# A change to a kernel

A Trainium2 kernel in raw Bass. Each change is traced through the code before it is run; then its result is given, and at the end why.

## The inputs

From the reference program:

~~~python
kernel_name = 'mk_vit_tower_cls_d1_tok_img2048_r4_435e9f'
~~~

The reference program's inputs, by name, type and shape:

~~~text
x: float32 [8, 256, 64, 2]
cls_tok: float32 [1, 1, 512]
L0_tok_log_dt: float32 [256]
L0_tok_B_ri: float32 [256, 64, 2]
L0_tok_inv_A_real: float32 [256, 64]
L0_tok_A_imag: float32 [256, 64]
L0_attn_Wq: float32 [512, 512]
L0_attn_bq: float32 [512]
L0_attn_Wk: float32 [512, 512]
L0_attn_bk: float32 [512]
L0_attn_Wv: float32 [512, 512]
L0_attn_bv: float32 [512]
L0_attn_Wo: float32 [512, 512]
L0_attn_bo: float32 [512]
L0_attn_spiral_weight: float32 [16]
L0_attn_helix_rotation: float32 [512]
L0_ffn_router_w: float32 [512, 8]
L0_ffn_router_b: float32 [8]
L0_ffn_expert_w: float32 [8, 512, 512]
L0_ffn_expert_b: float32 [8, 512]
L0_ffn_out_w: float32 [512, 512]
L0_ffn_out_b: float32 [512]
~~~

## The kernel

This version passes the check below. Parts that the changes do not touch are left out, as marked.

~~~python
from contextlib import ExitStack
import concourse.bass as bass
from concourse import mybir
F32 = mybir.dt.float32
F32R = mybir.dt.float32r
ALU = mybir.AluOpType
ACT = mybir.ActivationFunctionType
AX_X = mybir.AxisListType.X
P = 128
BANK = 512
EPS = 1e-5
TWO_PI_HI = 6.28125
TWO_PI_LO = 0.0019353071795864769
PI_SAFE = 3.1415925
ROUND_MAGIC = 12582912.0
def vit_tower_kernel(nc, x, cls_tok, log_dt, B_ri, inv_A_real, A_imag, Wq, bq, Wk, bk, Wv, bv, Wo, bo,
                     spiral, rot, router_w, router_b, expert_w, expert_b, out_w, out_b, out):
    NB, NH_SSM, NS, _ = x.shape
    D = Wq.shape[0]
    NHEAD = spiral.shape[0]
    DH = D // NHEAD
    NE = router_w.shape[1]
    KC = D // P
    HPC = P // DH
    HALVES = NH_SSM // P
    BODY = HALVES * P
    KEYS = BODY + 1
    KPAD = KEYS + 1
    S2 = 2 * NS
    NA = 8
    NBP = D // NA
    NLOW = NBP // 2
    PIECE = 8
    TILES = NB * HALVES
# ... lines 35 to 42 stand in the diff
        def sem(name):
            return whole.enter_context(nc.semaphore(name))
        ps = whole.enter_context(nc.psum_tensor("ps", [P, 8, BANK], F32))
        ident = sb(whole, "ident", [P, P])
        tok = sb(whole, "tok", [P, TILES + 1, D])
        attn = ExitStack()
        wqT_hi = sb(attn, "wqT_hi", [P, KC, D], F32R)
        wqT_lo = sb(attn, "wqT_lo", [P, KC, D], F32R)
        wkT_hi = sb(attn, "wkT_hi", [P, KC, D], F32R)
# ... lines 52 to 73 left out
        ring = sb(mk, "ring", [P, 2, 2, PIECE, 2, NS])
# ... lines 75 to 81 left out
        at = attn
# ... lines 83 to 105 left out
        negmax = sb(at, "negmax", [P, 4, HALVES])
        rowsum = sb(at, "rowsum", [P, 4, HALVES])
        rrec = sb(at, "rrec", [P, 4, HALVES])
        cstat = sb(at, "cstat", [NHEAD, 4])
        lnst = sb(at, "lnst", [P, HALVES, 6])
        lnmv = sb(at, "lnmv", [P, HALVES, 2])
        lnr = sb(at, "lnr", [P, 2, HALVES])
        mhalf = sb(at, "mhalf", [P, HALVES])
# ... lines 114 to 119 stand in the diff
        late.close()
        setup = ExitStack()
        w_raw2 = sb(setup, "w_raw2", [P, 2, KC, D])
        mask = sb(setup, "mask", [P, KC, P])
        vblk = sb(setup, "vblk", [P, KC, 32])
        bo_row = sb(setup, "bo_row", [1, D])
# ... lines 126 to 129 left out
        ffn = whole
        with ExitStack() as as_loaded:
            ew = sb(as_loaded, "ew", [P, NE, KC, D])
            rw = sb(as_loaded, "rw", [P, KC, NE])
# ... lines 134 to 162 stand in the diff
                  "d_par d_coef d_pow d_rl d_up d_lp d_wlo d_so d_rot d_ln d_x d_loT d_loqk d_max d_rc d_norm "
                  "d_scm d_scn d_ptc d_tck d_ot d_res d_qb d_wvlo d_vb d_u d_fin "
# ... lines 165 to 176 stand in the diff
        def _(sp):
            whole.enter_context(nc.allow_non_contiguous_dma(reason="a few hundred words of parameters"))
            sp.dma_start(ldt[:, :], log_dt.rearrange("(f p) -> p f", p=P)).then_inc(s["ld_par"], 16)
            sp.dma_start(iar[:, :, :], inv_A_real.rearrange("(f p) n -> p f n", p=P)).then_inc(s["ld_par"], 16)
            sp.dma_start(aim[:, :, :], A_imag.rearrange("(f p) n -> p f n", p=P)).then_inc(s["ld_par"], 16)
            sp.dma_start(b_in[:, :, :, :], B_ri.rearrange("(f p) n r -> p f n r", p=P)).then_inc(s["ld_par"], 16)
            sp.dma_start(x_in[:, :, :, :], x[:, 0:P].rearrange("c p n r -> p c n r")).then_inc(s["ld_x0"], 16)
            sp.dma_start(rcol[:, 0, :], rot.rearrange("(k p) -> p k", p=P)).then_inc(s["ld_rot"], 16)
# ... lines 185 to 188 left out
            sp.dma_start(q_bias[:, :], bq.rearrange("(k p) -> p k", p=P)).then_inc(s["ld_rot"], 16)
            sp.dma_start(k_bias[:, :], bk.rearrange("(k p) -> p k", p=P)).then_inc(s["ld_rot"], 16)
            sp.dma_start(w_raw[:, 0, :, :], Wq.rearrange("(o p) i -> p o i", p=P)).then_inc(s["ld_w0"], 16)
            sp.dma_start(w_raw[:, 1, :, :], Wk.rearrange("(o p) i -> p o i", p=P)).then_inc(s["ld_w1"], 16)
            sp.dma_start(bv_col[:, :], bv.rearrange("(k p) -> p k", p=P)).then_inc(s["ld_rot"], 16)
# ... lines 194 to 197 left out
            for hf in range(HALVES):
                for hb in range(NHB):
                    n = hf * NHB + hb
                    sp.wait_ge(s["a_so"], n + 1)
                    sp.dma_start(tok_dram[hf, :, hb * HB:(hb + 1) * HB, :],
                                 so[:, n % 2, :].rearrange("r (h b) -> r h b", h=HB)).then_inc(s_row[n % 2], 16)
                for row in s_row:
                    sp.wait_ge(row, 16 * NHB // 2 * (hf + 1))
                for hp in range(2):
                    for c in range(NB):
                        r0 = hp * 64 + c * NA
                        sp.dma_start(
                            tok[hp * 64:hp * 64 + 64, c * HALVES + hf, :].rearrange("h (a b) -> h a b", a=NA),
                            tok_dram[hf, r0:r0 + NA, :, :].rearrange("a h b -> h a b")).then_inc(s["m_tok"], 16)
            sp.wait_ge(s["t_mm"], HALVES * NHB)
            sp.wait_ge(s["m_tok"], 16 * 2 * NB * HALVES)
            sp.dma_start(w_raw2[:, 0, :, :], Wv.rearrange("(o p) i -> p o i", p=P)).then_inc(s["ld_wv"], 16)
            sp.dma_start(w_raw2[:, 1, :, :], Wo.rearrange("(o p) i -> p o i", p=P)).then_inc(s["ld_wv"], 16)
            sp.dma_start(bo_row[:, :], bo.rearrange("(a d) -> a d", a=1)).then_inc(s["ld_bo"], 16)
# ... lines 217 to 222 stand in the diff
            sp.wait_ge(s["d_fin"], 1)
            sp.dma_start(rw[:, :, :], router_w.rearrange("(k p) e -> p k e", p=P)
                         ).then_inc(s["ld_router"], 16)
            sp.dma_start(rb[:, :], router_b.rearrange("(a n) -> a n", a=1).broadcast_to([P, NE])
                         ).then_inc(s["ld_router"], 16)
            sp.dma_start(ob[:, :], out_b.rearrange("(a n) -> a n", a=1).broadcast_to([P, D])).then_inc(s["ld_bias"], 16)
            sp.dma_start(eb[:, :, :].rearrange("p e d -> p (e d)"),
                         expert_b.rearrange("e d -> (e d)").rearrange("(a n) -> a n", a=1).broadcast_to([P, NE * D])
# ... lines 231 to 237 stand in the diff
                    st = t % 2
                    sp.dma_start(out[t // 2, 1 + st * P:1 + st * P + P, :], tok[:, t, :]).then_inc(s["m_out"], 16)
                else:
                    sp.dma_start(out[:, 0, :], tok[0:NB, CLS, :]).then_inc(s["m_out"], 16)
            sp.wait_ge(s["m_out"], (TILES + 1) * 16)
        @block.gpsimd
        def _(pool):
            pool.memset(tok[:, CLS, :], 0.0).then_inc(s["c_cls"], 1)
            nc.gpsimd.memset(ident[:, :], 0.0).then_inc(s["c_ident"], 1)
            pool.wait_ge(s["c_ident"], 1)
            nc.gpsimd.affine_select(out=ident[:, :], in_=ident[:, :], compare_op=ALU.not_equal, fill=1.0, base=0,
                                    pattern=[[-1, P]], channel_multiplier=1).then_inc(s["c_ident"], 1)
            for hf in range(HALVES):
# ... lines 251 to 258 left out
                base = 6 * hf
# ... lines 260 to 262 left out
                pool.wait_ge(s["p_pow"], base + 2)
                pool.tensor_tensor(cr, cr, ctmp[:, :, :], ALU.subtract).then_inc(s["p_pow"], 1)
                pool.wait_ge(s["p_pow"], base + 3)
                pool.tensor_tensor(ctmp[:, :, :], xi, gr, ALU.mult).then_inc(s["p_pow"], 1)
                pool.tensor_tensor(cim, xr, gi, ALU.mult).then_inc(s["p_pow"], 1)
                pool.wait_ge(s["p_pow"], base + 5)
                pool.tensor_tensor(cim, cim, ctmp[:, :, :], ALU.add).then_inc(s["p_pow"], 1)
                pool.wait_ge(s["p_pow"], base + 6)
                pool.tensor_copy(ctmp[:, 0, 0:1], ident[:, 0:1]).then_inc(s["p_coef"], 1)
            pool.wait_ge(s["t_mm"], HALVES * NHB)
# ... lines 273 to 278 stand in the diff
            pool.memset(pclsT[:, :], 0.0).then_inc(s["c_fix"], 1)
            pool.memset(pccT[:, :], 0.0).then_inc(s["c_fix"], 1)
            pool.memset(e16[:, :], 0.0).then_inc(s["c_fix"], 1)
            pool.memset(u_sb[:, :], 0.0).then_inc(s["c_fix"], 1)
            pool.wait_ge(s["c_fix"], 6)
            pool.affine_select(out=mask[:, :, :], in_=mask[:, :, :], compare_op=ALU.is_ge, fill=0.0, base=0,
                               pattern=[[P, KC], [-DH, P]], channel_multiplier=1).then_inc(s["p_mask"], 1)
            for t, n in ((pclsT, BODY), (pccT, P)):
                pool.affine_select(out=t[:, :], in_=t[:, :], compare_op=ALU.not_equal, fill=1.0, base=-NHEAD,
                                   pattern=[[0, n]], channel_multiplier=1).then_inc(s["c_ones"], 1)
            pool.memset(e16[:, NHEAD:NHEAD + 1], 1.0).then_inc(s["c_ones"], 1)
            pool.wait_ge(s["p_mask"], 1)
            pool.affine_select(out=mask[:, :, :], in_=mask[:, :, :], compare_op=ALU.is_ge, fill=0.0, base=DH - 1,
                               pattern=[[-P, KC], [DH, P]], channel_multiplier=-1).then_inc(s["c_mask"], 1)
            def ln_pow(n):
                pool.wait_ge(s["d_ln"], n * 5 + 5)
                pool.tensor_tensor(lnr[:, 1, :], lnr[:, 0, :], mhalf[:, :], ALU.pow).then_inc(s["p_pow"], 1)
# ... lines 296 to 328 left out
            body(0, True, False)
            with pool.Fori(1, NB - 1) as c:
                body(c, False, False)
# ... lines 332 to 346 stand in the diff
            act.activation(prm[:, 0, :, :], iar[:, :, :], ACT.Exp).then_inc(s["a_exp"], 1)
            act.activation(dt2[:, 0, :], ldt[:, :], ACT.Exp).then_inc(s["a_exp"], 1)
            act.wait_ge(s["d_rot"], 2)
            act.activation(k_scale[:, :], rcol[:, 2, :], ACT.Sin).then_inc(s["a_sin"], 1)
            act.activation(rcol[:, 0, :], rcol[:, 3, :], ACT.Sin).then_inc(s["a_sin"], 1)
            def w_scale(raw, scale):
                for o in range(KC):
                    act.activation(raw[:, o, :], raw[:, o, :], ACT.Copy, scale=scale[:, o:o + 1]
                                   ).then_inc(s["a_wsc"], 1)
            def w_hi(dst, sem_hi, sem_t, n, bank0):
                for ic in range(KC):
                    act.wait_ge(s[sem_t], n * KC + ic + 1)
                    act.activation(dst[:, ic, :], ps[:, bank0 + ic, :], ACT.Copy).then_inc(s[sem_hi], 1)
# ... lines 360 to 366 left out
            def turned(n, dst, col):
# ... lines 368 to 370 left out
            for hf in range(HALVES):
                base = hf * 32
# ... lines 373 to 396 left out
            def hi_qk(c, m, first=False):
                ci, bank = m // 2, 6 + m % 2
                act.wait_ge(s["t_qk"], c * 2 * KC + m + 1)
                if m % 2 == 0:
                    for j in range(HPC):
                        rows = slice(j * DH, (j + 1) * DH)
                        e = act.activation(q_hi[rows, ci * HPC + j, :], ps[rows, bank, 0:BODY], ACT.Identity,
                                           bias=q_bias[rows, ci:ci + 1])
                    if first:
                        e = act.activation(qcls_hi[:, ci, :], ps[:, bank, BODY:KPAD], ACT.Identity,
                                           bias=q_bias[:, ci:ci + 1])
# ... lines 408 to 415 left out
            def exp_unit(c, j):
                act.wait_ge(s["d_max"], c * NHEAD + j + 1)
                for st in range(HALVES):
                    e = act.activation(prb[:, j % 4, st, 0:KEYS], ps[:, 2 * (j % 2) + st, 0:KEYS], ACT.Exp,
                                       bias=negmax[:, j % 4, st:st + 1], accum_out=rowsum[:, j % 4, st:st + 1])
# ... lines 421 to 431 left out
            def body(c, first, last):
                for j in range(NHEAD):
# ... lines 434 to 463 left out
                    if j == 1:
                        act.wait_ge(s["d_scm"], c + 1)
                        act.activation(pc[:, 0:KEYS], ps[0:NHEAD, 6, 0:KEYS], ACT.Exp, bias=cstat[:, 0:1],
                                       accum_out=cstat[:, 1:2]).then_inc(s["a_expc"], 1)
# ... lines 468 to 472 left out
            with act.Fori(1, NB - 1) as c:
# ... lines 474 to 476 left out
            keep_pt(last, NHEAD - 2)
            keep_pt(last, NHEAD - 1)
            hi_ot(last, 3)
# ... lines 480 to 524 stand in the diff
            def link(ins):
                n_par[0] += 1
                ins.then_inc(s["d_par"], 1)
                dve.wait_ge(s["d_par"], n_par[0])
            dve.wait_ge(s["ld_rot"], 16 * (4 + HPC))
            for i, (dst, shift) in enumerate(((2, 0.0), (3, 0.25))):
                t = prm[:, 7, 0, i * 16:i * 16 + KC]
                link(dve.tensor_scalar(t, rcol[:, 0, :], 1.0 / (TWO_PI_HI + TWO_PI_LO), shift, ALU.mult, ALU.add))
# ... lines 533 to 581 left out
            def step(ins):
                n_pow[0] += 1
                ins.then_inc(s["d_pow"], 1)
                dve.wait_ge(s["d_pow"], n_pow[0])
# ... lines 586 to 673 left out
            def lo_qk(c, m, first=False):
                ci, bank = m // 2, 6 + m % 2
# ... lines 676 to 679 left out
                if m % 2 == 0:
                    for j in range(HPC):
                        rows, h = slice(j * DH, (j + 1) * DH), ci * HPC + j
# ... lines 683 to 709 left out
            def top(c, j):
                dve.wait_ge(s["t_s"], c * NHEAD + j + 1)
                dve.tensor_reduce(negmax[:, j % 4, :], ps[:, 2 * (j % 2):2 * (j % 2) + 2, 0:KEYS], AX_X, ALU.max,
                                  negate=True).then_inc(s["d_max"], 1)
# ... lines 714 to 809 left out
            dve.tensor_tensor(oc_lo[:, :, 0:NB], ocls[:, :, :], oc_hi[:, :, 0:NB].bitcast(F32), ALU.subtract
                              ).then_inc(s["d_qb"], 1)
            residual(last, 0, 6)
            residual(last, 1, 7)
# ... lines 814 to 924 stand in the diff
            def w_turn(raw, sem_t, bank0):
                for ic in range(KC):
                    for o in range(KC):
                        mm = pe.transpose(ps[:, bank0 + ic, o * P:(o + 1) * P], raw[:, o, ic * P:(ic + 1) * P], ident[:, :])
# ... lines 929 to 934 left out
            def turn(n, parts):
                if n >= 4:
                    pe.wait_ge(s["a_tr"], n - 3)
                for k, part in enumerate(parts):
                    for q in range(4):
                        mm = pe.matmul(ps[:, n % 4, q * P:(q + 1) * P], part(q), ident[:, :], is_transpose=True,
                                       start=(k == 0 and q == 0), stop=(k == len(parts) - 1 and q == 3),
                                       skip_group_check=True)
                mm.then_inc(s["t_tr"], 1)
            for hf in range(HALVES):
                base = hf * 32
# ... lines 946 to 960 left out
                for hb in range(NHB):
# ... lines 962 to 964 left out
                    for i in range(HB):
                        for hp in range(2):
                            h = hp * 64 + hb * HB + i
                            bank = 4 + 2 * (n % 2) + i // 8
# ... lines 969 to 972 left out
            def split3(out_ap, lhs, rhs, start, stop, skip=False):
                (lh, ll), (rh, rl) = lhs, rhs
                for i, (a, b) in enumerate(((lh, rh), (ll, rh), (lh, rl))):
                    mm = pe.matmul(out_ap, a, b, start=start and i == 0, stop=stop and i == 2, skip_group_check=skip)
                return mm
# ... lines 978 to 1170 left out
            pe.matmul(ps[:, 6, :], pccT[:, :], u_sb[:, :], start=True, stop=False)
            for ic in range(KC):
                mm = split3(ps[:, 6, :], (oc_hi[:, ic, :], oc_lo[:, ic, :]), (woT_hi[:, ic, :], woT_lo[:, ic, :]),
# ... lines 1174 to 1229 stand in the diff
        'L0_ffn_expert_w', 'L0_ffn_expert_b', 'L0_ffn_out_w', 'L0_ffn_out_b']
_OUTS = [((8, 257, 512), 'float32')]
def kernel(**inputs):
# ... lines 1233 to 1249 left out
~~~

## The check

Each version is built for the chip and then run in the instruction-level simulator with its race detector on. The run must end, and the outputs must be finite and agree with the reference within bounds. A version can fail by a data race, a semaphore race, a deadlock, NaN or inf, wrong values, a read of memory that it has not written, or a refusal by the build. The simulator fills memory that was never written with NaN and refuses most reads of bytes that still belong to an earlier tile.

## Change 1, to the kernel above

~~~diff
--- before.py
+++ after.py
@@ -35,8 +35,15 @@
     CLS = TILES
     HB = 16
     NHB = P // 2 // HB
+    SEL = 2
+    NT = TILES + 1
+    COLS = NT * SEL
+    SLOTS = (SEL * NB * KEYS + NE * (P - 1)) // P
+    LOOPED = NT // 2
+    assert SLOTS % 4 == 0 and NT % 2 == 1
     QK_SLOT = {j: () for j in range(NHEAD)} | {9: (0,), 10: (1,), 11: (2,), 12: (3,), 13: (4,), 14: (5,), 15: (6, 7)}
     assert S2 == P and NBP * NA == D and NB * NA == 64 and HALVES == 2 and DH == 32
+    CHOSEN_STEP, ROUTE_STEPS = 11, 46
     with ExitStack() as whole:
         def sb(scope, name, shape, dt=F32):
             return scope.enter_context(nc.sbuf_tensor(name, shape, dt))
@@ -114,6 +121,7 @@
         ones = sb(at, "ones", [P, HALVES, HPC])
         qblk_hi = sb(at, "qblk_hi", [P, KC, P], F32R)
         qblk_lo = sb(at, "qblk_lo", [P, KC, P], F32R)
+        zero_row = sb(at, "zero_row", [P, D])
         late = ExitStack()
         prb = sb(late, "prb", [P, 4, HALVES, KPAD])
         pts = sb(late, "pts", [P, 8, HALVES, KPAD])
@@ -134,29 +142,43 @@
         ew_lo = sb(ffn, "ew_lo", [P, NE, KC, D], F32R)
         rw_lo = sb(ffn, "rw_lo", [P, KC, NE], F32R)
         ew_hi = sb(ffn, "ew_hi", [P, NE, KC, D], F32R)
-        ow = sb(ffn, "ow", [P, KC, D])
         rw_hi = sb(ffn, "rw_hi", [P, KC, NE], F32R)
         eb = sb(ffn, "eb", [P, NE, D])
         ob = sb(ffn, "ob", [P, D])
         rb = sb(ffn, "rb", [P, NE])
-        iota = sb(ffn, "iota", [P, NE])
-        xn = sb(ffn, "xn", [P, D])
-        xnT_hi = sb(ffn, "xnT_hi", [P, KC, P], F32R)
-        xnT_lo = sb(ffn, "xnT_lo", [P, KC, P], F32R)
-        act_out = sb(ffn, "act_out", [P, 2, D])
-        comb = sb(ffn, "comb", [P, D])
-        combT = sb(ffn, "combT", [P, KC, P])
-        st2 = sb(ffn, "st2", [P, 6])
-        mv2 = sb(ffn, "mv2", [P, 2])
-        rs2 = sb(ffn, "rs2", [P, 2])
-        mh2 = sb(ffn, "mh2", [P, 1])
-        lg = sb(ffn, "lg", [P, NE])
-        probs = sb(ffn, "probs", [P, NE])
-        rstat = sb(ffn, "rstat", [P, 4])
-        top8 = sb(ffn, "top8", [P, 8])
-        idx8 = sb(ffn, "idx8", [P, 8], mybir.dt.uint32)
-        idxf = sb(ffn, "idxf", [P, 2])
-        gates = sb(ffn, "gates", [P, 2, NE])
+        rows = sb(ffn, "rows", [P, 4, D])
+        mean_var = sb(ffn, "mean_var", [P, NT, 2])
+        rstd = sb(ffn, "rstd", [P, NT])
+        gates = sb(ffn, "gates", [P, NT, SEL])
+        slot_of = sb(ffn, "slot_of", [P, COLS], mybir.dt.uint32)
+        expert_of = sb(ffn, "expert_of", [P, SLOTS], mybir.dt.int32)
+        with ExitStack() as at_end:
+            combT = sb(at_end, "combT", [P, 2, KC, P])
+            comb = sb(at_end, "comb", [P, D])
+        xnT_hi = sb(ffn, "xnT_hi", [P, 2, KC, P], F32R)
+        xnT_lo = sb(ffn, "xnT_lo", [P, 2, KC, P], F32R)
+        with ExitStack() as at_end:
+            ow = sb(at_end, "ow", [P, KC, D])
+        rt = ffn
+        before = sb(rt, "before", [P, P])
+        all_one = sb(rt, "all_one", [P, P])
+        iota_e = sb(rt, "iota_e", [P, NE])
+        iota_s = sb(rt, "iota_s", [P, SLOTS])
+        valid = sb(rt, "valid", [P, 1])
+        spare = sb(rt, "spare", [P, 1])
+        mh2 = sb(rt, "mh2", [P, NT])
+        st2 = sb(rt, "st2", [P, NT, 6])
+        probs = sb(rt, "probs", [P, NT, NE])
+        rsum = sb(rt, "rsum", [P, 3, NT])
+        top8 = sb(rt, "top8", [P, NT, 8])
+        idx8 = sb(rt, "idx8", [P, NT, 8], mybir.dt.uint32)
+        idxf = sb(rt, "idxf", [P, NT, SEL])
+        chosen = sb(rt, "chosen", [P, COLS, NE])
+        cum = sb(rt, "cum", [P, 2, COLS, NE])
+        cnt = sb(rt, "cnt", [P, NE])
+        tile0 = sb(rt, "tile0", [P, NE + 1])
+        slotf = sb(rt, "slotf", [P, COLS])
+        reached = sb(rt, "reached", [P, SLOTS, NE])
         s = {}
         for n in ("c_cls c_zero ld_par ld_x0 ld_x1 ld_w0 ld_w1 ld_cls ld_rot ld_wv ld_bo c_ident c_ones c_fix c_mask "
                   "a_exp a_sin a_wsc a_whi a_tr a_so a_expc a_v a_hiT a_hiqk a_exps a_pt a_ot a_wvhi a_fin "
@@ -165,12 +187,26 @@
                   "p_coef p_pow p_pc p_ptc p_mask "
                   "t_w t_tr t_mm t_x t_qk t_v t_sc t_tc t_op t_s t_tp t_tck t_pv t_wv t_vb t_u t_fin "
                   "m_tok m_out "
-                  "ld_router ld_bias ld_outw p_const p_rstd p_outb d_ln2 d_xn d_rwlo d_loxn d_route d_gate d_ewlo d_pre d_comb d_out "
-                  "a_rwhi a_hixn a_rexp a_ewhi a_gelu a_combT t_xn t_router t_expert t_comb t_out").split():
+                  "ld_router ld_bias ld_outw p_const p_rstd p_outb d_ln2 d_xn d_rwlo d_loxn d_route d_ewlo d_xs d_pre d_comb d_out "
+                  "d_gcomb d_loxs a_hixs a_y t_xs t_y "
+                  "a_rwhi a_hixn a_route a_ewhi a_combT t_xn t_router t_rank t_comb t_out p_zero ld_zero").split():
             s[n] = sem(n)
+        sent = [sem(f"sent{i}") for i in range(4)]
+        ld_xs = [sem(f"ld_xs{i}") for i in range(2)]
+        st_y = [sem(f"st_y{i}") for i in range(2)]
+        got_y = [sem(f"got_y{i}") for i in range(2)]
         ld_ew = [sem(f"ld_ew{e}") for e in range(NE)]
         s_row = [sem(f"m_row{i}") for i in range(2)]
         tok_dram = nc.dram_tensor("tok_dram", [HALVES, P, 64, NBP], F32).ap()
+        x_slots = nc.dram_tensor("x_slots", [(SLOTS + 1) * P, D], F32).ap()
+        y_slots = nc.dram_tensor("y_slots", [(SLOTS + 1) * P, D], F32).ap()
+        def tiles_in_pairs(engine, step):
+            step(0, 0, True)
+            step(1, 1, True)
+            with engine.Fori(1, LOOPED) as pair:
+                step(2 * pair, 0, False)
+                step(2 * pair + 1, 1, False)
+            step(NT - 1, 0, False)
         block = whole.enter_context(nc.Block())
         bc = lambda ap, shape: ap.broadcast_to(shape)
         @block.sync
@@ -217,6 +253,10 @@
             def load_expert(e):
                 sp.dma_start(ew[:, e, :, :], expert_w[e].rearrange("(k p) d -> p k d", p=P)
                              ).then_inc(ld_ew[e], 16)
+            sp.wait_ge(s["p_zero"], 1)
+            sp.dma_start(x_slots.rearrange("(i p) d -> p i d", p=P),
+                         zero_row[:, :].unsqueeze(1).broadcast_to([P, SLOTS + 1, D])).then_inc(s["ld_zero"], 16)
+            sp.dma_start(y_slots[SLOTS * P:, :], zero_row[:, :]).then_inc(s["ld_zero"], 16)
             sp.wait_ge(s["t_qk"], NB * 2 * KC)
             for e in range(NE // 2):
                 load_expert(e)
@@ -231,7 +271,25 @@
                          ).then_inc(s["ld_bias"], 16)
             for e in range(NE // 2, NE):
                 load_expert(e)
+            for i, done in enumerate(sent):
+                sp.wait_ge(done, 16 * SEL * len(range(i, NT, 4)))
             sp.dma_start(ow[:, :, :], out_w.rearrange("(k p) d -> p k d", p=P)).then_inc(s["ld_outw"], 16)
+            def load_slots(i, u, first):
+                if not first:
+                    sp.wait_ge(s["t_xs"], i - 1)
+                sp.dma_start(rows[:, u % 2, :], x_slots.rearrange("(i p) d -> i p d", p=P)[i]).then_inc(ld_xs[u % 2], 16)
+            def store_slots(i, u):
+                sp.wait_ge(s["a_y"], i + 1)
+                sp.dma_start(y_slots.rearrange("(i p) d -> i p d", p=P)[i], rows[:, 2 + u % 2, :]
+                             ).then_inc(st_y[u % 2], 16)
+            load_slots(0, 0, True)
+            load_slots(1, 1, True)
+            with sp.Fori(0, SLOTS // 2 - 1) as k:
+                for u in range(2):
+                    load_slots(2 * k + u + 2, u, False)
+                    store_slots(2 * k + u, u)
+            store_slots(SLOTS - 2, 0)
+            store_slots(SLOTS - 1, 1)
             for t in range(TILES + 1):
                 sp.wait_ge(s["d_out"], t + 1)
                 if t < TILES:
@@ -273,6 +331,7 @@
             pool.wait_ge(s["m_tok"], 16 * 2 * NB * HALVES)
             for part in (q_hi, q_lo):
                 pool.memset(part[:, :, :].bitcast(F32), 0.0).then_inc(s["c_zero"], 1)
+            pool.memset(zero_row[:, :], 0.0).then_inc(s["p_zero"], 1)
             pool.memset(mhalf[:, :], -0.5).then_inc(s["c_ones"], 1)
             pool.memset(ones[:, :, :], 1.0).then_inc(s["c_fix"], 1)
             pool.memset(mask[:, :, :], 1.0).then_inc(s["c_fix"], 1)
@@ -332,15 +391,43 @@
             body(NB - 1, False, True)
             pool.wait_ge(s["d_fin"], 1)
             pool.memset(mh2[:, :], -0.5).then_inc(s["p_const"], 1)
-            pool.iota(iota[:, :], pattern=[[1, NE]], base=0, channel_multiplier=0,
+            for table, step, n in ((iota_e, 1, NE), (iota_s, 1, SLOTS)):
+                pool.iota(table[:, :], pattern=[[step, n]], base=0, channel_multiplier=0,
+                          allow_small_or_imprecise_dtypes=True).then_inc(s["p_const"], 1)
+            pool.iota(spare[:, :], pattern=[[0, 1]], base=SLOTS * P, channel_multiplier=1,
                       allow_small_or_imprecise_dtypes=True).then_inc(s["p_const"], 1)
-            pool.wait_ge(s["p_const"], 2)
+            for table in (before, all_one, valid):
+                pool.memset(table[:, :], 1.0).then_inc(s["p_const"], 1)
+            pool.wait_ge(s["p_const"], 7)
+            pool.affine_select(out=before[:, :], in_=before[:, :], compare_op=ALU.is_ge, fill=0.0, base=-1,
+                               pattern=[[1, P]], channel_multiplier=-1).then_inc(s["p_const"], 1)
+            pool.affine_select(out=valid[:, :], in_=valid[:, :], compare_op=ALU.is_ge, fill=0.0, base=NB - 1,
+                               pattern=[[0, 1]], channel_multiplier=-1).then_inc(s["p_const"], 1)
+            pool.affine_select(out=spare[:, :], in_=spare[:, :], compare_op=ALU.is_ge, fill=0.0, base=-NB,
+                               pattern=[[0, 1]], channel_multiplier=1).then_inc(s["p_const"], 1)
+            pool.wait_ge(s["d_ln2"], 2 * NT + 1)
+            pool.tensor_tensor(rstd[:, :], rstd[:, :], mh2[:, :], ALU.pow).then_inc(s["p_rstd"], 1)
+            pool.wait_ge(s["ld_zero"], 32)
+            pool.wait_ge(s["d_route"], ROUTE_STEPS)
+            for t in range(NT):
+                pool.wait_ge(s["d_xs"], t + 1)
+                for k in range(SEL):
+                    pool.indirect_dma_start(
+                        out=x_slots, out_offset=bass.IndirectOffsetOnAxis(ap=slot_of[:, SEL * t + k:SEL * t + k + 1], axis=0),
+                        in_=rows[:, t % 4, :], in_offset=None).then_inc(sent[t % 4], 16)
             pool.wait_ge(s["ld_bias"], 32)
-            with pool.Fori(0, TILES + 1) as t:
-                pool.wait_ge(s["d_ln2"], t * 3 + 3)
-                pool.tensor_tensor(rs2[:, 1:2], rs2[:, 0:1], mh2[:, :], ALU.pow).then_inc(s["p_rstd"], 1)
-                pool.wait_ge(s["d_xn"], t + 1)
+            with pool.Fori(0, NT) as t:
                 pool.tensor_tensor(tok[:, t, :], tok[:, t, :], ob[:, :], ALU.add).then_inc(s["p_outb"], 1)
+            for done in st_y:
+                pool.wait_ge(done, 16 * SLOTS // 2)
+            for t in range(NT):
+                if t >= 2:
+                    pool.wait_ge(s["d_gcomb"], 2 * (t - 1))
+                for k in range(SEL):
+                    pool.indirect_dma_start(
+                        out=rows[:, 2 * (t % 2) + k, :], out_offset=None, in_=y_slots,
+                        in_offset=bass.IndirectOffsetOnAxis(ap=slot_of[:, SEL * t + k:SEL * t + k + 1], axis=0)
+                        ).then_inc(got_y[t % 2], 16)
         @block.scalar
         def _(act):
             act.wait_ge(s["ld_par"], 64)
@@ -480,45 +567,51 @@
             act.wait_ge(s["d_fin"], 1)
             act.wait_ge(s["ld_router"], 32)
             act.activation(rw_hi[:, :, :], rw[:, :, :], ACT.Copy).then_inc(s["a_rwhi"], 1)
-            def hi_xn(t):
-                act.wait_ge(s["t_xn"], t + 1)
-                act.activation(xnT_hi[:, :, :], ps[:, 4, :].rearrange("p (k t) -> p k t", k=KC), ACT.Copy
-                               ).then_inc(s["a_hixn"], 1)
-            def route_exp(t):
-                act.wait_ge(s["d_route"], t * 8 + 2)
-                act.activation(probs[:, :], lg[:, :], ACT.Exp, bias=rstat[:, 0:1], accum_out=rstat[:, 1:2]
-                               ).then_inc(s["a_rexp"], 1)
             def hi_expert(e):
                 act.wait_ge(ld_ew[e], 16)
                 act.activation(ew_hi[:, e, :, :], ew[:, e, :, :], ACT.Copy).then_inc(s["a_ewhi"], 1)
-            def gelu(t, e, first):
-                act.wait_ge(s["d_pre"], t * NE + e + 1)
-                if e >= 2 or not first:
-                    act.wait_ge(s["d_comb"], t * NE + e - 1)
-                act.activation(act_out[:, e % 2, :], ps[:, e % 4, :], ACT.Gelu_apprx_tanh).then_inc(s["a_gelu"], 1)
-            def tile(t, first, last):
-                for e in range(NE):
-                    if first and e < NE // 2:
-                        hi_expert(e + NE // 2)
-                    if e == NE - 1 and not last:
-                        act.wait_ge(s["t_expert"], (t + 1) * NE)
-                        hi_xn(t + 1)
-                    gelu(t, e, first)
+            def hi_turned(turned, bank, u, done):
+                act.activation(xnT_hi[:, u, :, :], ps[:, bank, :].rearrange("p (k t) -> p k t", k=KC), ACT.Copy
+                               ).then_inc(s[done], 1)
+            def hi_xn(t, u, first):
+                act.wait_ge(s["t_xn"], t + 1)
+                if not first:
+                    act.wait_ge(s["t_router"], t - 1)
+                hi_turned("t_xn", 4 + u, u, "a_hixn")
+            tiles_in_pairs(act, hi_xn)
+            act.wait_ge(s["d_route"], 3)
+            act.activation(probs[:, :, :], probs[:, :, :], ACT.Exp).then_inc(s["a_route"], 1)
+            for e in range(NE):
+                hi_expert(e)
+            def hi_xs(i, u, first):
+                act.wait_ge(s["t_xs"], i + 1)
+                if not first:
+                    act.wait_ge(s["t_y"], i - 1)
+                hi_turned("t_xs", 4 + u % 2, u % 2, "a_hixs")
+            def gelu(i, u, first):
+                act.wait_ge(s["d_pre"], i + 1)
+                if not first:
+                    act.wait_ge(st_y[u % 2], 8 * (i - u) )
+                act.activation(rows[:, 2 + u % 2, :], ps[:, u, :], ACT.Gelu_apprx_tanh).then_inc(s["a_y"], 1)
+            hi_xs(0, 0, True)
+            hi_xs(1, 1, True)
+            gelu(0, 0, True)
+            hi_xs(2, 0, False)
+            gelu(1, 1, True)
+            with act.Fori(1, SLOTS // 2 - 1) as k:
+                for u in range(2):
+                    hi_xs(2 * k + u + 1, u + 1, False)
+                    gelu(2 * k + u, u, False)
+            hi_xs(SLOTS - 1, 1, False)
+            gelu(SLOTS - 2, 0, False)
+            gelu(SLOTS - 1, 1, False)
+            def keep_combT(t, u, first):
                 act.wait_ge(s["t_comb"], t + 1)
                 if not first:
-                    act.wait_ge(s["t_out"], t)
-                act.activation(combT[:, :, :], ps[:, 5, :].rearrange("p (k t) -> p k t", k=KC), ACT.Copy
+                    act.wait_ge(s["t_out"], t - 1)
+                act.activation(combT[:, u, :, :], ps[:, 4 + u, :].rearrange("p (k t) -> p k t", k=KC), ACT.Copy
                                ).then_inc(s["a_combT"], 1)
-                if not last:
-                    route_exp(t + 1)
-            hi_xn(0)
-            route_exp(0)
-            for e in range(NE // 2):
-                hi_expert(e)
-            tile(0, True, False)
-            with act.Fori(1, TILES) as t:
-                tile(t, False, False)
-            tile(TILES, False, True)
+            tiles_in_pairs(act, keep_combT)
         @block.vector
         def _(dve):
             n_par = [0]
@@ -814,111 +907,144 @@
             dve.wait_ge(s["t_fin"], 1)
             dve.tensor_tensor(tok[0:NB, CLS, :], ps[0:NB, 6, :], tok[0:NB, CLS, :], ALU.add).then_inc(s["d_fin"], 1)
             dve.wait_ge(s["d_fin"], 1)
-            def stats(t):
-                dve.bn_stats(st2[:, :], tok[:, t, :]).then_inc(s["d_ln2"], 1)
-            def variance(t):
-                dve.bn_aggr(mv2[:, :], st2[:, :]).then_inc(s["d_ln2"], 1)
-                dve.wait_ge(s["d_ln2"], t * 3 + 2)
-                dve.tensor_scalar(rs2[:, 0:1], mv2[:, 1:2], EPS, None, ALU.add).then_inc(s["d_ln2"], 1)
-            def normalise(t):
-                dve.wait_ge(s["p_rstd"], t + 1)
-                dve.tensor_scalar(xn[:, :], tok[:, t, :], mv2[:, 0:1], rs2[:, 1:2], ALU.subtract, ALU.mult
-                                  ).then_inc(s["d_xn"], 1)
-            def lo_xn(t):
-                dve.wait_ge(s["a_hixn"], t + 1)
-                dve.tensor_tensor(xnT_lo[:, :, :], ps[:, 4, :].rearrange("p (k t) -> p k t", k=KC),
-                                  xnT_hi[:, :, :].bitcast(F32), ALU.subtract).then_inc(s["d_loxn"], 1)
-            def residual_out(t):
-                dve.wait_ge(s["t_out"], t + 1)
-                dve.wait_ge(s["p_outb"], t + 1)
-                dve.tensor_tensor(tok[:, t, :], ps[:, 6, :], tok[:, t, :], ALU.add).then_inc(s["d_out"], 1)
-            def route(t, finish):
-                n = t * 8
-                dve.wait_ge(s["t_router"], t + 1)
-                dve.tensor_tensor(lg[:, :], ps[:, 7, 0:NE], rb[:, :], ALU.add).then_inc(s["d_route"], 1)
-                dve.wait_ge(s["d_route"], n + 1)
-                dve.tensor_reduce(rstat[:, 0:1], lg[:, :], AX_X, ALU.max, negate=True).then_inc(s["d_route"], 1)
-                dve.wait_ge(s["a_rexp"], t + 1)
-                dve.reciprocal(rstat[:, 2:3], rstat[:, 1:2]).then_inc(s["d_route"], 1)
-                dve.wait_ge(s["d_route"], n + 3)
-                dve.tensor_scalar(probs[:, :], probs[:, :], rstat[:, 2:3], None, ALU.mult).then_inc(s["d_route"], 1)
-                dve.wait_ge(s["d_route"], n + 4)
-                finish()
-                dve.max(top8[:, :], probs[:, :]).then_inc(s["d_route"], 1)
-                dve.wait_ge(s["d_route"], n + 5)
-                dve.tensor_tensor(rstat[:, 3:4], top8[:, 0:1], top8[:, 1:2], ALU.add).then_inc(s["d_route"], 1)
-                dve.max_index(idx8[:, :], top8[:, :], probs[:, :]).then_inc(s["d_route"], 1)
-                dve.wait_ge(s["d_route"], n + 6)
-                dve.reciprocal(rstat[:, 2:3], rstat[:, 3:4]).then_inc(s["d_route"], 1)
-                dve.wait_ge(s["d_route"], n + 8)
-                g = t * 5
-                dve.tensor_scalar(top8[:, 0:2], top8[:, 0:2], rstat[:, 2:3], None, ALU.mult).then_inc(s["d_gate"], 1)
-                dve.tensor_copy(idxf[:, :], idx8[:, 0:2]).then_inc(s["d_gate"], 1)
-                dve.wait_ge(s["d_gate"], g + 2)
-                for i in range(2):
-                    dve.tensor_scalar(gates[:, i, :], iota[:, :], idxf[:, i:i + 1], top8[:, i:i + 1], ALU.is_equal,
-                                      ALU.mult).then_inc(s["d_gate"], 1)
-                dve.wait_ge(s["d_gate"], g + 4)
-                dve.tensor_tensor(gates[:, 0, :], gates[:, 0, :], gates[:, 1, :], ALU.add).then_inc(s["d_gate"], 1)
-                dve.wait_ge(s["d_gate"], g + 5)
-            def lo_expert(e):
-                dve.wait_ge(s["a_ewhi"], e + 1)
-                dve.tensor_tensor(ew_lo[:, e, :, :], ew[:, e, :, :], ew_hi[:, e, :, :].bitcast(F32), ALU.subtract
-                                  ).then_inc(s["d_ewlo"], 1)
-            def add_bias(t, e):
-                dve.wait_ge(s["t_expert"], t * NE + e + 1)
-                dve.tensor_tensor(ps[:, e % 4, :], ps[:, e % 4, :], eb[:, e, :], ALU.add).then_inc(s["d_pre"], 1)
-            def combine(t, e):
-                dve.wait_ge(s["a_gelu"], t * NE + e + 1)
-                gate = gates[:, 0, e:e + 1]
-                if e == 0:
-                    dve.tensor_scalar(comb[:, :], act_out[:, 0, :], gate, None, ALU.mult).then_inc(s["d_comb"], 1)
-                else:
-                    dve.wait_ge(s["d_comb"], t * NE + e)
-                    dve.scalar_tensor_tensor(out=comb[:, :], in0=act_out[:, e % 2, :], scalar=gate, in1=comb[:, :],
-                                             op0=ALU.mult, op1=ALU.add).then_inc(s["d_comb"], 1)
-            def tile(t, first, last):
-                for e in range(NE):
-                    if first and e < NE // 2:
-                        lo_expert(e + NE // 2)
-                    if e == 1 and not last:
-                        stats(t + 1)
-                        dve.wait_ge(s["d_ln2"], (t + 1) * 3 + 1)
-                    add_bias(t, e)
-                    if e == 1 and not last:
-                        variance(t + 1)
-                    if e == 3 and not last:
-                        normalise(t + 1)
-                    if e >= 1:
-                        if e == 1:
-                            dve.wait_ge(s["t_comb"], t)
-                        combine(t, e - 1)
-                if not last:
-                    lo_xn(t + 1)
-                combine(t, NE - 1)
-                if not last:
-                    route(t + 1, (lambda: residual_out(t - 1)) if not first else
-                          (lambda: dve.memset(idxf[:, :], 0.0)))
-            dve.wait_ge(s["p_const"], 2)
-            stats(0)
-            dve.wait_ge(s["d_ln2"], 1)
-            variance(0)
-            normalise(0)
+            for t in range(NT):
+                dve.bn_stats(st2[:, t, :], tok[:, t, :]).then_inc(s["d_ln2"], 1)
+            dve.wait_ge(s["d_ln2"], NT)
+            for t in range(NT):
+                dve.bn_aggr(mean_var[:, t, :], st2[:, t, :]).then_inc(s["d_ln2"], 1)
+            dve.wait_ge(s["d_ln2"], 2 * NT)
+            dve.tensor_scalar(rstd[:, :], mean_var[:, :, 1], EPS, None, ALU.add).then_inc(s["d_ln2"], 1)
             dve.wait_ge(s["a_rwhi"], 1)
             dve.tensor_tensor(rw_lo[:, :, :], rw[:, :, :], rw_hi[:, :, :].bitcast(F32), ALU.subtract
                               ).then_inc(s["d_rwlo"], 1)
-            lo_xn(0)
+            dve.wait_ge(s["p_rstd"], 1)
+            def normalise(t, buffer, done):
+                dve.tensor_scalar(rows[:, buffer, :], tok[:, t, :], mean_var[:, t, 0:1], rstd[:, bass.ds(t, 1)], ALU.subtract,
+                                  ALU.mult).then_inc(s[done], 1)
+            def lo_turned(bank, u, done):
+                dve.tensor_tensor(xnT_lo[:, u, :, :], ps[:, bank, :].rearrange("p (k t) -> p k t", k=KC),
+                                  xnT_hi[:, u, :, :].bitcast(F32), ALU.subtract).then_inc(s[done], 1)
+            def front(t, u, first):
+                if not first:
+                    dve.wait_ge(s["t_xn"], t - 1)
+                dve.tensor_scalar(rows[:, u, :], tok[:, t, :], mean_var[:, t, 0:1], rstd[:, bass.ds(t, 1)], ALU.subtract,
+                                  ALU.mult).then_inc(s["d_xn"], 1)
+                if not (first and u == 0):
+                    dve.wait_ge(s["a_hixn"], t)
+                    lo_turned(4 + (u + 1) % 2, (u + 1) % 2, "d_loxn")
+            tiles_in_pairs(dve, front)
+            dve.wait_ge(s["a_hixn"], NT)
+            lo_turned(4, 0, "d_loxn")
+            n_route = [0]
+            def then(ins):
+                n_route[0] += 1
+                ins.then_inc(s["d_route"], 1)
+                dve.wait_ge(s["d_route"], n_route[0])
+            per_tile = lambda ap: bc(ap.unsqueeze(2), [P, NT, NE])
+            dve.wait_ge(s["t_router"], NT)
             dve.wait_ge(s["ld_router"], 32)
-            route(0, lambda: None)
-            for e in range(NE // 2):
-                lo_expert(e)
+            dve.wait_ge(s["p_const"], 10)
+            then(dve.tensor_tensor(probs[:, :, :], ps[:, 7, 0:NT * NE].rearrange("p (t e) -> p t e", e=NE),
+                                   bc(rb[:, :].unsqueeze(1), [P, NT, NE]), ALU.add))
+            then(dve.tensor_reduce(rsum[:, 0, :], probs[:, :, :], AX_X, ALU.max))
+            then(dve.tensor_tensor(probs[:, :, :], probs[:, :, :], per_tile(rsum[:, 0, :]), ALU.subtract))
+            dve.wait_ge(s["a_route"], 1)
+            then(dve.tensor_reduce(rsum[:, 1, :], probs[:, :, :], AX_X, ALU.add))
+            then(dve.reciprocal(rsum[:, 2, :], rsum[:, 1, :]))
+            then(dve.tensor_tensor(probs[:, :, :], probs[:, :, :], per_tile(rsum[:, 2, :]), ALU.mult))
+            for t in range(NT):
+                e = dve.max(top8[:, t, :], probs[:, t, :])
+            then(e)
+            for t in range(NT):
+                e = dve.max_index(idx8[:, t, :], top8[:, t, :], probs[:, t, :])
+            then(e)
+            then(dve.tensor_copy(idxf[:, :, :], idx8[:, :, 0:SEL]))
+            then(dve.tensor_tensor(chosen[:, :, :], bc(iota_e[:, :].unsqueeze(1), [P, COLS, NE]),
+                                   bc(idxf[:, :, :].rearrange("p t k -> p (t k)").unsqueeze(2), [P, COLS, NE]),
+                                   ALU.is_equal))
+            last_tile = chosen[:, COLS - SEL:COLS, :]
+            then(dve.tensor_scalar(last_tile, last_tile, valid[:, 0:1], None, ALU.mult))
+            n_chosen = n_route[0]
+            assert n_chosen == CHOSEN_STEP
+            then(dve.tensor_tensor(rsum[:, 0, :], top8[:, :, 0], top8[:, :, 1], ALU.add))
+            then(dve.reciprocal(rsum[:, 1, :], rsum[:, 0, :]))
+            then(dve.tensor_tensor(gates[:, :, :], top8[:, :, 0:SEL], bc(rsum[:, 1, :].unsqueeze(2), [P, NT, SEL]),
+                                   ALU.mult))
+            dve.wait_ge(s["t_rank"], 1)
+            in_column = ps[:, 0, 0:COLS * NE].rearrange("p (c e) -> p c e", e=NE)
+            of_column = ps[:, 1, 0:COLS * NE].rearrange("p (c e) -> p c e", e=NE)
+            then(dve.tensor_copy(cum[:, 0, :, :], of_column))
+            level, a = 1, 0
+            while level < COLS:
+                then(dve.tensor_copy(cum[:, 1 - a, 0:level, :], cum[:, a, 0:level, :]))
+                then(dve.tensor_tensor(cum[:, 1 - a, level:, :], cum[:, a, level:, :], cum[:, a, 0:COLS - level, :],
+                                       ALU.add))
+                level, a = 2 * level, 1 - a
+            then(dve.tensor_scalar(cnt[:, :], cum[:, a, COLS - 1, :], P / 2 - 0.5, 1.0 / P, ALU.add, ALU.mult))
+            then(dve.tensor_scalar(cnt[:, :], cnt[:, :], ROUND_MAGIC, ROUND_MAGIC, ALU.add, ALU.subtract))
+            then(dve.memset(tile0[:, 0:1], 0.0))
+            for e in range(NE):
+                then(dve.tensor_tensor(tile0[:, e + 1:e + 2], tile0[:, e:e + 1], cnt[:, e:e + 1], ALU.add))
+            total, z = cum[:, a, :, :], cum[:, 1 - a, :, :]
+            then(dve.tensor_tensor(z, total, of_column, ALU.subtract))
+            then(dve.tensor_tensor(z, z, in_column, ALU.add))
+            then(dve.tensor_scalar(cnt[:, :], tile0[:, 0:NE], float(P), None, ALU.mult))
+            then(dve.tensor_tensor(z, z, bc(cnt[:, :].unsqueeze(1), [P, COLS, NE]), ALU.add))
+            then(dve.tensor_tensor(z, z, chosen[:, :, :], ALU.mult))
+            then(dve.tensor_reduce(slotf[:, :], z, AX_X, ALU.add))
+            then(dve.tensor_scalar(slotf[:, COLS - SEL:COLS], slotf[:, COLS - SEL:COLS], spare[:, 0:1], None, ALU.add))
+            then(dve.tensor_copy(slot_of[:, :], slotf[:, :]))
+            assert n_route[0] == ROUTE_STEPS, n_route[0]
+            then(dve.tensor_tensor(reached[:, :, 0:NE - 1], bc(iota_s[:, :].unsqueeze(2), [P, SLOTS, NE - 1]),
+                                   bc(tile0[:, 1:NE].unsqueeze(1), [P, SLOTS, NE - 1]), ALU.is_ge))
+            then(dve.tensor_reduce(iota_s[:, :], reached[:, :, 0:NE - 1], AX_X, ALU.add))
+            then(dve.tensor_copy(expert_of[:, :], iota_s[:, :]))
+            for t in range(NT):
+                if t >= 4:
+                    dve.wait_ge(sent[t % 4], 16 * SEL * (t // 4))
+                else:
+                    dve.wait_ge(s["t_xn"], NT)
+                dve.tensor_scalar(rows[:, t % 4, :], tok[:, t, :], mean_var[:, t, 0:1], rstd[:, bass.ds(t, 1)], ALU.subtract,
+                                  ALU.mult).then_inc(s["d_xs"], 1)
+                if t >= 2 and t % 2 == 0:
+                    e = t // 2 - 1
+                    dve.wait_ge(s["a_ewhi"], e + 1)
+                    dve.tensor_tensor(ew_lo[:, e, :, :], ew[:, e, :, :], ew_hi[:, e, :, :].bitcast(F32), ALU.subtract
+                                      ).then_inc(s["d_ewlo"], 1)
+            def lo_xs(i, u):
+                dve.wait_ge(s["a_hixs"], i + 1)
+                lo_turned(4 + u % 2, u % 2, "d_loxs")
+            def add_bias(i, u):
+                e = dve.value_load(expert_of[0:1, bass.ds(i, 1)], min_val=0, max_val=NE - 1)
+                dve.wait_ge(s["t_y"], i + 1)
+                dve.tensor_tensor(ps[:, u, :], ps[:, u, :], eb[:, e, :], ALU.add).then_inc(s["d_pre"], 1)
             dve.wait_ge(s["ld_bias"], 32)
-            tile(0, True, False)
-            with dve.Fori(1, TILES) as t:
-                tile(t, False, False)
-            tile(TILES, False, True)
-            residual_out(TILES - 1)
-            residual_out(TILES)
+            lo_xs(0, 0)
+            with dve.Fori(0, SLOTS // 2 - 1) as k:
+                for u in range(2):
+                    lo_xs(2 * k + u + 1, u + 1)
+                    add_bias(2 * k + u, u)
+            lo_xs(SLOTS - 1, 1)
+            add_bias(SLOTS - 2, 0)
+            add_bias(SLOTS - 1, 1)
+            def combine(t, u, first):
+                dve.wait_ge(got_y[u], 16 * (t - u) + 32)
+                if not (first and u == 0):
+                    dve.wait_ge(s["t_comb"], t)
+                dve.tensor_scalar(comb[:, :], rows[:, 2 * u, :], gates[:, t, 0:1], None, ALU.mult
+                                  ).then_inc(s["d_gcomb"], 1)
+                dve.wait_ge(s["d_gcomb"], 2 * t + 1)
+                dve.scalar_tensor_tensor(out=comb[:, :], in0=rows[:, 2 * u + 1, :], scalar=gates[:, t, 1:2],
+                                         in1=comb[:, :], op0=ALU.mult, op1=ALU.add).then_inc(s["d_gcomb"], 1)
+                if not first:
+                    residual_out(t - 2, u)
+            def residual_out(t, u):
+                dve.wait_ge(s["t_out"], t + 1)
+                dve.tensor_tensor(tok[:, t, :], ps[:, 6 + u, :], tok[:, t, :], ALU.add).then_inc(s["d_out"], 1)
+            dve.wait_ge(s["p_outb"], NT)
+            tiles_in_pairs(dve, combine)
+            residual_out(NT - 2, 1)
+            residual_out(NT - 1, 0)
         @block.tensor
         def _(pe):
             pe.wait_ge(s["c_ident"], 2)
@@ -1174,56 +1300,68 @@
                             False, ic == KC - 1)
             mm.then_inc(s["t_fin"], 1)
             pe.wait_ge(s["d_fin"], 1)
-            def turn_xn(t):
-                pe.wait_ge(s["d_xn"], t + 1)
+            def turn(src, bank):
                 for k in range(KC):
-                    mm = pe.transpose(ps[:, 4, k * P:(k + 1) * P], xn[:, k * P:(k + 1) * P], ident[:, :])
-                mm.then_inc(s["t_xn"], 1)
-            def router(t):
+                    mm = pe.transpose(ps[:, bank, k * P:(k + 1) * P], src[:, k * P:(k + 1) * P], ident[:, :])
+                return mm
+            def route(t, u):
                 pe.wait_ge(s["d_loxn"], t + 1)
                 for k in range(KC):
-                    mm = split3(ps[:, 7, 0:NE], (xnT_hi[:, k, :], xnT_lo[:, k, :]), (rw_hi[:, k, :], rw_lo[:, k, :]),
-                                k == 0, k == KC - 1)
+                    mm = split3(ps[:, 7, bass.ds(t * NE, NE)], (xnT_hi[:, u, k, :], xnT_lo[:, u, k, :]),
+                                (rw_hi[:, k, :], rw_lo[:, k, :]), k == 0, k == KC - 1)
                 mm.then_inc(s["t_router"], 1)
-            def expert(t, e, first):
-                if first:
-                    pe.wait_ge(s["d_ewlo"], e + 1)
-                if e >= 4 or not first:
-                    pe.wait_ge(s["a_gelu"], t * NE + e - 3)
+            def front(t, u, first):
+                pe.wait_ge(s["d_xn"], t + 1)
+                turn(rows[:, u], 4 + u).then_inc(s["t_xn"], 1)
+                if not (first and u == 0):
+                    route(t - 1, (u + 1) % 2)
+            pe.wait_ge(s["d_rwlo"], 1)
+            tiles_in_pairs(pe, front)
+            route(NT - 1, 0)
+            pe.wait_ge(s["d_route"], CHOSEN_STEP)
+            flat = chosen[:, :, :].rearrange("p c e -> p (c e)")
+            pe.matmul(ps[:, 0, 0:COLS * NE], before[:, :], flat, start=True, stop=True)
+            pe.matmul(ps[:, 1, 0:COLS * NE], all_one[:, :], flat, start=True, stop=True).then_inc(s["t_rank"], 1)
+            def turn_xs(i, u):
+                pe.wait_ge(ld_xs[u % 2], 8 * (i - u % 2) + 16)
+                turn(rows[:, u % 2], 4 + u % 2).then_inc(s["t_xs"], 1)
+            def expert(i, u, first):
+                e = pe.value_load(expert_of[0:1, bass.ds(i, 1)], min_val=0, max_val=NE - 1)
+                pe.wait_ge(s["d_loxs"], i + 1)
+                if not first:
+                    pe.wait_ge(s["a_y"], i - 1)
                 for k in range(KC):
-                    mm = split3(ps[:, e % 4, :], (xnT_hi[:, k, :], xnT_lo[:, k, :]),
+                    mm = split3(ps[:, u, :], (xnT_hi[:, u, k, :], xnT_lo[:, u, k, :]),
                                 (ew_hi[:, e, k, :], ew_lo[:, e, k, :]), k == 0, k == KC - 1)
-                mm.then_inc(s["t_expert"], 1)
-            def turn_comb(t):
-                pe.wait_ge(s["d_comb"], (t + 1) * NE)
-                for k in range(KC):
-                    mm = pe.transpose(ps[:, 5, k * P:(k + 1) * P], comb[:, k * P:(k + 1) * P], ident[:, :])
-                mm.then_inc(s["t_comb"], 1)
-            def project_out(t):
+                mm.then_inc(s["t_y"], 1)
+            pe.wait_ge(s["d_route"], ROUTE_STEPS + 3)
+            pe.wait_ge(s["d_ewlo"], NE)
+            turn_xs(0, 0)
+            turn_xs(1, 1)
+            expert(0, 0, True)
+            turn_xs(2, 0)
+            expert(1, 1, True)
+            with pe.Fori(1, SLOTS // 2 - 1) as k:
+                for u in range(2):
+                    turn_xs(2 * k + u + 1, u + 1)
+                    expert(2 * k + u, u, False)
+            turn_xs(SLOTS - 1, 1)
+            expert(SLOTS - 2, 0, False)
+            expert(SLOTS - 1, 1, False)
+            def project_out(t, u):
                 pe.wait_ge(s["a_combT"], t + 1)
                 for k in range(KC):
-                    mm = pe.matmul(ps[:, 6, :], combT[:, k, :], ow[:, k, :], start=(k == 0), stop=(k == KC - 1))
+                    mm = pe.matmul(ps[:, 6 + u, :], combT[:, u, k, :], ow[:, k, :], start=(k == 0), stop=(k == KC - 1))
                 mm.then_inc(s["t_out"], 1)
-            def tile(t, first, last):
-                for e in range(NE):
-                    if e == NE - 2 and not last:
-                        turn_xn(t + 1)
-                    expert(t, e, first)
-                if not first:
-                    project_out(t - 1)
-                if not last:
-                    router(t + 1)
-                turn_comb(t)
-            turn_xn(0)
-            pe.wait_ge(s["d_rwlo"], 1)
-            router(0)
-            tile(0, True, False)
+            def back(t, u, first):
+                pe.wait_ge(s["d_gcomb"], 2 * t + 2)
+                turn(comb, 4 + u).then_inc(s["t_comb"], 1)
+                if not (first and u == 0):
+                    project_out(t - 1, (u + 1) % 2)
             pe.wait_ge(s["ld_outw"], 16)
-            with pe.Fori(1, TILES) as t:
-                tile(t, False, False)
-            tile(TILES, False, True)
-            pe.wait_ge(s["d_out"], TILES)
-            project_out(TILES)
+            tiles_in_pairs(pe, back)
+            pe.wait_ge(s["d_out"], NT - 2)
+            project_out(NT - 1, 0)
 _INS = ['x', 'cls_tok', 'L0_tok_log_dt', 'L0_tok_B_ri', 'L0_tok_inv_A_real', 'L0_tok_A_imag', 'L0_attn_Wq',
         'L0_attn_bq', 'L0_attn_Wk', 'L0_attn_bk', 'L0_attn_Wv', 'L0_attn_bv', 'L0_attn_Wo', 'L0_attn_bo',
         'L0_attn_spiral_weight', 'L0_attn_helix_rotation', 'L0_ffn_router_w', 'L0_ffn_router_b',
~~~

### Trace

1. Hunks in order.
 - Constants SEL, NT, COLS, SLOTS and LOOPED, plus two step counts.
 - `zero_row` [P, D] joins scope `at`.
 - The ffn tensors are redone: `rows` (4 buffers), `combT`/`comb` under `xnT_hi`/`xnT_lo`, `ow` under the routing tables.
 - New semaphores: `sent`, `ld_xs`, `st_y`, `got_y`, `p_zero`, `ld_zero` and others. New DRAM tensors: `x_slots`, `y_slots`.
 - SP: zero-fill, slot loads and stores, waits on `sent`.
 - Pool: memset of `zero_row`, constants, scatters, gathers.
 - ACT: hi parts, Exp, GELU, `combT`.
 - DVE: statistics, routing chain, bias, combine.
 - PE: banks 4/5 for turns, 7 router, 0/1 ranks and experts, 6/7 projection.

2. Constants. NB=8, D=512, KEYS=257, TILES=16, so NT=17 and COLS=34. With NE=8, SLOTS=(4112+1016)//128=40, and 40%4=0. Route steps: 11 through `last_tile`; gates reach 14; the cum copy is 15; levels 1, 2, 4, 8, 16, 32 add 12, giving 27; cnt twice is 29; memset 30; eight tile0 adds 38; the last eight end at 46. Both asserts hold, and PE's `ROUTE_STEPS + 3` = 49 is met by the three later steps.

3. Routing arithmetic. `before[p,m]` is 1 when m-p-1>=0, so bank 0 holds counts of earlier rows. Six toggles leave a=0, an inclusive prefix; minus `of_column`, plus `in_column`, gives the rank. Tile count: (n+63.5)/128 rounded gives 0 for n=0, 1 for n=1 and n=128: a ceiling. `reached` sums to an expert in 0..7. COLS*NE=272 and NT*NE=136 fit one bank. Each router group closes before the next starts, and first_mm clears bits, not data (the Trainium skill, PSUM page). Values are right.

4. Front pipeline. `tiles_in_pairs` runs 0, 1, 2..15, 16. PE turn(t) into bank 4+t%2 follows route(t-2), which waited `d_loxn` t-1. DVE reuses `rows[u]` after `t_xn` t-1. ACT reuses `xnT_hi[u]` after `t_router` t-1. p_const: 1+2+1+3=7, then 10, as waited. `d_ln2`: 17+17+1=35=2*NT+1. Closed.

5. Scatter. For t=4, DVE waits `sent[0]` 32, exactly the two DMAs of tile 0; t=16 waits 128 after four tiles. SP waits 160, 128, 128, 128. Destinations: valid rows have unique slots. In the last tile rows p>=8 have `chosen` zero for both k, so both columns become `spare` = 5120+p. The k=0 and k=1 scatters of t=16 are issued back to back with no wait and both write DRAM rows 5128..5247. The data is equal (zeros), so values survive, but the two writes are unordered. The maximum row 5247 is inside 5248.

6. Expert loop. `ld_xs` wait is 8*(i-u%2)+16: i=0 gives 16, i=2 gives 32, i=39 gives 320. PE's turn_xs(2) to bank 4 follows expert(0), which waited `d_loxs` 1. expert(i) waits `a_y` i-1 before reusing bank u. hi_xs(i) waits `t_y` i-1. gelu(2) waits `st_y[0]` 16. Loops end with hi 38, gelu 37, then the three tail calls. A cycle? SP load 3 sits behind store 0, which needs gelu 0, which needs expert 0, already issued. No deadlock.

7. Combine. The gather for t=2 waits `d_gcomb` 2, meaning combine(0) is finished. combine(16) waits `got_y[0]` 288=9*32. Is bank 6+u rewritten before its residual is read? project_out(t-1) follows `d_gcomb` 2t+2, and residual_out(t-3) precedes that in DVE's FIFO; the last projection waits `d_out` 15. `comb` lies over `xnT_lo`, whose last read precedes `st_y`. Closed.

8. Overlays. `ow` is loaded after all `sent`; the routing tables are last used by DVE before its first `d_xs`. Safe.

9. Space in bytes per partition. ident 512 + tok 34816 = 35328. ew_lo and ew_hi 131072 and rw parts 256 give 166656. eb 16384, ob 2048, rb 32 give 185120. rows 8192 gives 193312. The five small ones, 636, give 193948. xnT pair 8192 gives 202140. Tables: 512+512+32+160+4+4+68+408+544+204+544+544+136+1088+2176+32+36+136+1280 = 8420, giving 210560. Against about 208 KiB (212992) this fits, with padding of a few hundred bytes. It also shows that ffn covers nearly the whole partition above `tok`, so attention memory must be reused by it.

10. Where is `zero_row`? It is in `at`, with `late` (prb 8256 and pts 16512) allocated above it, so it ends below about 188300. ffn tensors fill 35328 to 210560 without gaps of 2048, so `zero_row` must share bytes with one of them (ew, ew_hi, eb, ob or rb, or the first of `rows`). The lines that fix which one are left out.

11. Who orders the reuse? SP reads it in `zero_row[:, :].unsqueeze(1).broadcast_to(...)` with `.then_inc(s["ld_zero"], 16)`, and again for y_slots. The only wait is Pool's `pool.wait_ge(s["ld_zero"], 32)`, just before the scatters. Writers of the candidates: SP's ew loads after `t_qk` or `d_fin`; ACT's `hi_expert` after `ld_ew[e]` and `d_route` 3; SP's eb/ob/rb loads after `d_fin`; DVE's front into `rows` after `p_rstd`. Does any of these imply `ld_zero`? `p_rstd` is incremented before Pool's `ld_zero` wait; `d_fin` and `t_qk` come from compute that never looks at it. The DMA page says completion is not FIFO per issuing engine and that only the completion semaphore orders dependent accesses. The overwrite of `zero_row` is therefore ordered by nothing, although in time the fill likely ended long before.

12. Weighing. Counts, values and pipelines close. Two unordered pairs remain: the DMA read of `zero_row` against the ffn tensor written over it, present on every schedule as a missing order and met first; then the double scatter into spare rows at t=16. Neither damages values in a likely run, so the failure would come from the race detector. The forecast is a data race, with doubt about whether the detector counts same-queue DMA order.

Verdict before the run: it fails with a data race (chance of passing: 42 in 100).

### Result

The version failed with a data race.

~~~text
RaceCondition: Single-core race (core 0)
WRITE(x_slots) without proper synchronization with prior op WRITE(x_slots) that updates sent0 to 144, but this WRITE only waited on sent0 >= 128. Both are SDMA packets (numbered per (queue, engine) ring, over the whole run, in the order their producers registered them): prior is packet #32 on SWDGE queue 0 (qPoolDynamic) engine 0; current is packet #33 on SWDGE queue 0 (qPoolDynamic) engine 0: same ring (engine 0), but no packet from #32 up to (not including) #33 carries DMB or WB, and a bit on the later packet itself orders nothing before it. Remedy: DMB or WB on the earlier packet (or one be [cut]
Prior Instruction I-602 :  PL DMACopy out=[dt.float32@x_slots_set:[[512, 5248], [1, 512]]] in=[dt.float32@rows_set:[[2048, 128], [1, 512]], dt.uint32@slot_of_set+32:[[34, 128], [1, 1]], R[Pool_last_index_600]] queue=qPoolDynamic mode=Copy oob_is_err=True cce_op=AluOpType.bypass single_packet=False ant_dge_precooked=False  update:S[sent0]+=16
Current Instruction I-605 :  PL DMACopy out=[dt.float32@x_slots_set:[[512, 5248], [1, 512]]] in=[dt.float32@rows_set:[[2048, 128], [1, 512]], dt.uint32@slot_of_set+33:[[34, 128], [1, 1]], R[Pool_last_index_603]] queue=qPoolDynamic mode=Copy oob_is_err=True cce_op=AluOpType.bypass single_packet=False ant_dge_precooked=False  update:S[sent0]+=16
~~~

## Trying a fix

Step 5 found this fault. I-602 is tile 16's k=0 scatter (slot_of+32, raising sent0 to 144); I-605 is its k=1 scatter (slot_of+33), knowing only sent0 >= 128. Rows 5128 to 5247 coincide. The second scatter must wait for 144, which covers every engine.

~~~diff
--- before.py
+++ after.py
@@ -413,4 +413,6 @@
                 pool.wait_ge(s["d_xs"], t + 1)
                 for k in range(SEL):
+                    if t == NT - 1 and k > 0:
+                        pool.wait_ge(sent[t % 4], 16 * (SEL * (t // 4) + k))
                     pool.indirect_dma_start(
                         out=x_slots, out_offset=bass.IndirectOffsetOnAxis(ap=slot_of[:, SEL * t + k:SEL * t + k + 1], axis=0),
~~~

At t=16, k=1 the wait is 16*(2*4+1) = 144: eight earlier scatters on sent[0] plus k=0, all issued, so it cannot deadlock. The total of 160 for SP is unchanged, and other tiles use unique slots. Gathers only read spare rows. The remaining risk is a later fault hidden until now, such as reuse of zero_row or in the expert loop, though the recounted waits there close. Chance of passing: 77 in 100.

The patched version passed the check.

The run confirms that one wait between the two scatters of tile 16 satisfies the check, and no later fault showed; the patched version was not run on a chip. The patch cures the fault: the second write now starts after the first has landed. It gives up the overlap of those two scatters, rows 0 to 7 included, whose slots were already distinct. The sixteen earlier tiles need no such wait, since their slots are unique.

## Why change 1 failed

The deciding rule is the message's: within one ring a later packet's write is not ordered after an earlier packet's write by their places in the ring alone; here the second scatter had not waited for the first one's full count, and no barrier stands between them. The Trainium skill's DMA page agrees that an earlier DMA's write is known to have landed only once its full completion count has arrived, even on one queue. Before the change there were no slots in DRAM and no scatters.

On a chip no harm follows from this pair: both scatters write the same source `rows[:, t % 4, :]`, and `load_slots` reads only slots 0..39, never the spare rows. Only the checker objects.

The trace in hindsight. The class was forecast for the wrong leading cause. Step 5 found the reported pair exactly, but step 12 put it second.

Step 12 is false in "met first" of the `zero_row` pair: the run reported the x_slots scatters, and the patched version keeps the `zero_row` reuse and passes. Step 11's "ordered by nothing" is not established: it rests on a placement that step 10 says is left out, and it skips the rule that, within one queue of one engine, a later packet's write comes after an earlier packet's read. Across engines nothing is ordered, and whether a chip is safe there is not run.

The failing run settles the doubt about same-queue DMA order for two writes: a shared ring is not enough.

To carry over. When masked or padding rows of indirect scatters are sent to a spare area, check that no two scatters in flight can name the same spare row, even if they write equal bytes that nobody reads. The same holds for any two DMA writes to the same bytes: give them separate bytes, or order the second after the first has landed.
